# A change to a kernel

A Trainium2 kernel in raw Bass. Each change is traced through the code before it is run; then its result is given, and at the end why.

## The inputs

From the reference program:

~~~python
kernel_name = 'mk_xattn_ffn_d2_seqx_r4_2155e6'
~~~

The reference program's inputs, by name, type and shape:

~~~text
x: float32 [8, 256, 256]
ctx_1024: float32 [8, 256, 256]
mask_Bx1x1xS2_ff0: float32 [8, 1, 1, 256]
L0_xattn_cq_w: float32 [256, 256]
L0_xattn_cq_b: float32 [256]
L0_xattn_ck_w: float32 [256, 256]
L0_xattn_ck_b: float32 [256]
L0_xattn_cv_w: float32 [256, 256]
L0_xattn_cv_b: float32 [256]
L0_xattn_co_w: float32 [256, 256]
L0_xattn_co_b: float32 [256]
L0_xattn_co_g: float32 [256]
L0_xattn_co_be: float32 [256]
L0_xattn_sq_w: float32 [256, 256]
L0_xattn_sq_b: float32 [256]
L0_xattn_sk_w: float32 [256, 256]
L0_xattn_sk_b: float32 [256]
L0_xattn_sv_w: float32 [256, 256]
L0_xattn_sv_b: float32 [256]
L0_xattn_so_w: float32 [256, 256]
L0_xattn_so_b: float32 [256]
L0_xattn_so_g: float32 [256]
L0_xattn_so_be: float32 [256]
L0_xattn_fi_w: float32 [256, 1024]
L0_xattn_fi_b: float32 [1024]
L0_xattn_fo_w: float32 [1024, 256]
L0_xattn_fo_b: float32 [256]
L0_xattn_fo_g: float32 [256]
L0_xattn_fo_be: float32 [256]
L0_ffn_router_w: float32 [8, 256]
L0_ffn_router_b: float32 [8]
L0_ffn_experts_inter: float32 [7, 256, 1024]
L0_ffn_experts_out: float32 [7, 1024, 256]
L1_xattn_W_q: float32 [256, 256]
L1_xattn_b_q: float32 [256]
L1_xattn_W_k: float32 [256, 256]
L1_xattn_b_k: float32 [256]
L1_xattn_W_v: float32 [256, 256]
L1_xattn_b_v: float32 [256]
L1_xattn_W_o: float32 [256, 256]
L1_xattn_b_o: float32 [256]
L1_ffn_w_router: float32 [256]
L1_ffn_W1: float32 [256, 1024]
L1_ffn_b1: float32 [1024]
L1_ffn_W2: float32 [1024, 256]
L1_ffn_b2: float32 [256]
~~~

## The kernel

This version passes the check below. Parts that the changes do not touch are left out, as marked.

~~~python
from contextlib import ExitStack
import concourse.bass as bass
import numpy as np
from concourse import mybir
F32 = mybir.dt.float32
F32R = mybir.dt.float32r
U32 = mybir.dt.uint32
ACT = mybir.ActivationFunctionType
ALU = mybir.AluOpType
AX = mybir.AxisListType
P = 128
B, S, D, H = 8, 256, 256, 16
DH = D // H
NT = B * S // P
TB = S // P
KD = D // P
HG = H // 2
F = 1024
KF = F // P
NE = 7
CAP = B * S // 8
K_SELECT = S // 2
EPS = 1e-5
QSCALE = float(1.0 / np.sqrt(DH))
MASK_ROW = 3 * DH
MAX_ROW = MASK_ROW + 2
SROWS = MASK_ROW + 2
NA = 2 * B
NSET = 3
STEP, F_STEP, E_STEP, M_STEP = 8, 6, 7, 5
T_F0 = STEP * (NA + 1) + 6.5
T_E0 = T_F0 + F_STEP * (B - 1) + 23.5
T_C0 = T_E0 + E_STEP * NE + 21
T_M0 = T_C0 + STEP * (B - 1) + 18.5
(R_CV, R_CO, R_CG, R_CBE, R_SV, R_SO, R_SG, R_SBE, R_FO, R_FG, R_FBE) = range(11)
(R_LV, R_LO, R_B2, R_RT) = range(4)
SEMS = '''x_ld0 x_ld1 w_ld0 w_ld1 w_ld2 w_ld3 wraw_ld0 wraw_ld1 w_lo_s rowsF_ld rowsC_ld small_ld rowsA_ld mw_ld mask_in mask_out mask_zero zero_out
    ctx_ld ctx_hi_s x_ld2 mask_ld0 mask_ld1 mask_ld2 stk_k0 stk_k1 stk_k2 stk_q0 stk_q1 stk_q2 stk_m0 stk_m1 stk_m2
    ident_s zeros_s init_d init_p vext_s cols_s mask_s w0_hi w0_lo rw_done consts_s
    xn_var xn_ready h_ready ctx_ready hT_ps hT_hi_s hT_ready q_ps q_hi_s q_split k_ps k_hi_s k_split v_ps v_ready
    s_ps s_max mT_ps m_row st_ps exp_done pv_ps o_ev oT_ps o_norm aT_ps aT_hi_s aT_ready op_ps res_s ln_var resb_ready
    fT_ps fT_hi_s fT_ready fc1_ps gelu hid_hi hid_ready fc2_ps fres_s f_var f_sc f_nrm f_norm x_add f_var2 f_sc2 fh_ready
    lT_ps lT_hi_s lT_ready log_ps lg_done rt_e rt_exp rt_m cum_ps rt_idx scat
    ew_ld0 ew_ld1 ew_ld2 ew_ld3 xe_ld0 xe_ld1 xT_ps xT_s efc1_ps erelu efc2_ps y_ready st_y0 st_y1 kst_one
    gat_ld0 gat_ld1 gat_ld2 gat_ld3 comb_a comb_s xh_s score_s spread_s srow_ps onehot sel_ps selT_s ohT_ps ohT_s sig_t
    mfc1_ps mgelu mfc2_ps proc_s upd_ps x_out st_out dchain pchain'''.split()
class Chain:
    def __init__(self, eng, sem):
        self.eng, self.sem, self.n = eng, sem, 0
    def __call__(self, ins):
        self.n += 1
        ins.then_inc(self.sem, 1)
        self.eng.wait_ge(self.sem, self.n)
def side_by_side(*programs):
    waiting = [(next(p), n, p) for n, p in enumerate(programs)]
    while waiting:
        step, n, p = min(waiting, key=lambda w: w[:2])
        waiting.remove((step, n, p))
        try:
            waiting.append((next(p), n, p))
        except StopIteration:
            pass
def build(nc, x, ctxT, mask, wA, colA, rowA, fi, fo, fib, rw, rb, ein, eout, wC, colC, rowC, w1, w2, b1, out):
    moe_in = nc.dram_tensor("moe_in", [NE * CAP, D], F32, kind="Internal").ap()
    moe_out = nc.dram_tensor("moe_out", [NE * CAP + 1, D], F32, kind="Internal").ap()
    mask_dram = nc.dram_tensor("mask_dram", [B + 1, 2, HG, S], F32, kind="Internal").ap()
    x_t = x.rearrange("(t p) d -> p t d", p=P)
    out_t = out.rearrange("(t p) d -> p t d", p=P)
    scope = [ExitStack()]
    def sb(name, shape, dt=F32):
        return scope[-1].enter_context(nc.sbuf_tensor(name, shape, dt))
    def sem(name):
        return scope[0].enter_context(nc.semaphore(name))
    with scope[0] as root:
        ps = root.enter_context(nc.psum_tensor("ps", [P, 8 * 512], F32))
        S_PS, T_PS, PV_PS = ps[:, 0:1024], ps[:, 1024:2048], ps[:, 2048:2560]
        G = [ps[:, 2560 + 512 * i:3072 + 512 * i] for i in range(3)]
        xres = sb("xres", [P, NT, D])
        hres = sb("hres", [P, NT, D])
        lg = sb("lg", [P, NT, 8])
        ident = sb("ident", [P, P])
        half = sb("half", [P, 2])
        vext = [sb(f"vext{j}", [P, TB, H, 2 * DH]) for j in range(NSET)]
        probs = [sb(f"prob{r}", [P, 2, TB, S]) for r in range(4)]
        hT_hi, hT_lo = sb("hT_hi", [P, KD, S], F32R), sb("hT_lo", [P, KD, S], F32R)
        c_hi = [sb(f"c_hi{i}", [P, KD, S], F32R) for i in range(2)]
        c_lo = [sb(f"c_lo{i}", [P, KD, S], F32R) for i in range(2)]
        aT_hi, aT_lo = sb("aT_hi", [P, KD, S], F32R), sb("aT_lo", [P, KD, S], F32R)
        oext = sb("oext", [P, 4, S])
        attn = sb("attn", [P, TB, D])
        res = sb("res", [P, TB, D])
# ... lines 92 to 114 left out
        msum = sb("msum", [P, 8])
        wsel = sb("wsel", [P, NT, 2])
        slf = sb("slf", [P, NT, 2])
        slu = sb("slu", [P, NT, 2], U32)
        noop = sb("noop", [P, NT])
        red = sb("red", [P, NT])
        score = sb("score", [P, B, TB])
        sig = sb("sig", [P, B, TB])
        above = sb("above", [P, TB, 2])
        trank = sb("trank", [P, TB])
        def overlay(shapes):
            scope.append(ExitStack())
            tiles = [sb(*s) for s in shapes]
            scope.pop().close()
            return tiles
        KS = [P, HG, S]
# ... lines 131 to 148 left out
        W = [[(hi[:, i], lo[:, i]) for i in range(4)] for hi, lo in ((w0_hi, w0_lo), (w1_hi, w1_lo), (w0_hi, w0_lo))]
        fo_hi, fo_lo = (v[:].rearrange("p a k n -> p (a k n)").rearrange("p (k n) -> p k n", k=KF) for v in (w0_hi, w0_lo))
        sm = {k: sem(k) for k in SEMS}
        def mm3(pe, dst, lhs, rhs, first, last):
            pe.matmul(dst, lhs[0], rhs[0], start=first, stop=False)
            pe.matmul(dst, lhs[1], rhs[0], start=False, stop=False)
            return pe.matmul(dst, lhs[0], rhs[1], start=False, stop=last)
        def pe_project_T(pe, dst, w, src):
            for m in range(KD):
                for k in range(KD):
                    last = mm3(pe, dst[:, m * S:(m + 1) * S],
                               [v[:, k, m * P:(m + 1) * P] for v in w], [v[:, k, :] for v in src], k == 0, k == KD - 1)
            return last
        def pe_project(pe, dst, w, src):
            for t in range(TB):
                for k in range(KD):
                    last = mm3(pe, dst[:, t * D:(t + 1) * D],
                               [v[:, k, t * P:(t + 1) * P] for v in src], [v[:, k, :] for v in w], k == 0, k == KD - 1)
            return last
        def pe_transpose(pe, dst, src):
            for k in range(KD):
                for t in range(TB):
                    last = pe.transpose(dst[:, k * S + t * P:k * S + (t + 1) * P], src[:, t, k * P:(k + 1) * P], ident[:])
            return last
        def flat(v):
            return v.rearrange("p k s -> p (k s)")
        def hb(n):
            return hres[:, TB * (n % B):TB * (n % B) + TB, :]
        def xb(n):
            return xres[:, TB * (n % B):TB * (n % B) + TB, :]
        def used(n):
            return n // NSET + 1
        ITEMS = range(3 * B)
        CROSS, SELF, SECOND = 0, 1, 2
        def layer(n):
            return n // B
        def first_of(n):
            return 0 if n < NA else NA
        def end_of(n):
            return NA if n < NA else 3 * B
        def start_of(n):
            return STEP * n if n < NA else T_C0 + STEP * (n - NA)
        def k_bank(n):
            return G[0] if n else G[2]
        def score_pair(n, p):
            return T_PS if n == first_of(n) and p % 2 else S_PS
        PARTS = {"q": (q_parts[:, 0], q_parts[:, 0], q_parts[:, 1]), "k": (k_parts[:, 0], k_parts[:, 1], k_parts[:, 0])}
        def srows(n):
            return MASK_ROW if layer(n) == SECOND else SROWS
        def max_row(n):
            return MASK_ROW if layer(n) == SECOND else MAX_ROW
        def kv_start(n):
            return T_E0 + (n - NA + 5) * E_STEP if n in (NA, NA + 1) else start_of(n)
        def gbuf(f):
            return [probs[2 * (f % 2) + i][:].rearrange("p i t s -> p (i t s)") for i in range(2)]
        def hid(f):
            return qst[1 + f % 2], kst[1 + f % 2]
        def fT(f):
            return (hT_hi, hT_lo) if f % 2 == 0 else (c_hi[0], c_lo[0])
        LT = (c_hi[1], c_lo[1])
        def ffn_start(f):
            return T_F0 + F_STEP * f
        NCHUNK = 16
        T_CHUNK = [6 + 9 * i for i in range(8)] + [STEP * B + 30 + 9 * i for i in range(4)] + [T_E0 + 5 + 3 * i for i in range(4)]
        def chunk(i):
            if i < 4 or i >= 12:
                a, j = (1, i) if i < 4 else (2, i - 12)
                src = wA[4 + j] if i < 4 else wC[j]
                return src.rearrange("(k p) n -> p k n", p=P), flat(W[a][j][0]), flat(W[a][j][1]), QSCALE if j == 0 else 1.0
            if i < 8:
                k, half_n = (i - 4) // 2, slice(512 * (i % 2), 512 * (i % 2) + 512)
                return fi[k * P:(k + 1) * P, half_n], fi_hi[:, k, half_n], fi_lo[:, k, half_n], 1.0
            k = 2 * (i - 8)
            return fo[k * P:(k + 2) * P, :].rearrange("(k p) n -> p k n", p=P), flat(fo_hi[:, k:k + 2]), flat(fo_lo[:, k:k + 2]), 1.0
        GROUPS = [(0, 4), (4, 6), (6, 7), (7, 8)]
        def group_start(g):
            return ffn_start(GROUPS[g][1] - 1) + 15.5
        def tiles_of(g):
            return TB * GROUPS[g][0], TB * GROUPS[g][1]
        E_BUF = [0, 3, 1, 2, 0, 3, 0]
        E_USE = [E_BUF[:e].count(E_BUF[e]) for e in range(NE)]
        def expert_start(e):
            return T_E0 + E_STEP * e
        def e_weights(e):
            win, wout = ebuf[E_BUF[e]]
            return win[:].rearrange("p (k n) -> p k n", k=KD), wout[:].rearrange("p (k n) -> p k n", k=KF)
        XE = (attn, res)
        XT = [oext[:, 2 * i:2 * i + 2, :] for i in range(2)]
        YE = [flat(vext[0][:].rearrange("p t h e -> p t (h e)"))[:, 512 * i:512 * (i + 1)] for i in range(2)]
        def e_hidden(e):
            return [probs[2 * (e % 2) + i][:].rearrange("p i t s -> p (i t s)") for i in range(2)]
        def e_out(e):
            return PV_PS if e % 2 == 0 else G[2]
        def mod_start(i):
            return T_M0 + M_STEP * i
        RT = dict(wts=0, rank=128, rmask=256, tmp=384, valid=512, slotx=640, gt=768, eq=1280, pick=1792, part=1920)
        with nc.Block() as block:
            @block.sync
            def _(sp):
                def setup():
                    yield -100
                    sp.dma_start(xres[:, 0:TB, :], x_t[:, 0:TB, :]).then_inc(sm["x_ld0"], 16)
                    yield -98
                    for i in (1, 0):
                        sp.dma_start(w0_raw[i], wA[i].rearrange("(k p) n -> p k n", p=P)).then_inc(sm[f"w_ld{i}"], 16)
                    sp.dma_start(cols[:, 0:4, :], colA).then_inc(sm["cols_s"], 16)
                    sp.dma_start(cols[:, 4:6, :], colC).then_inc(sm["cols_s"], 16)
                    sp.dma_start(xres[:, TB:2 * TB, :], x_t[:, TB:2 * TB, :]).then_inc(sm["x_ld1"], 16)
                    sp.dma_start(w0_raw[2], wA[2].rearrange("(k p) n -> p k n", p=P)).then_inc(sm["w_ld2"], 16)
                    sp.dma_start(rows[:, 0:2, :], rowA[0:2].unsqueeze(0).to_broadcast([P, 2, D])).then_inc(sm["rowsA_ld"], 16)
                    sp.dma_start(w0_raw[3], wA[3].rearrange("(k p) n -> p k n", p=P)).then_inc(sm["w_ld3"], 16)
                    sp.dma_start(xres[:, 2 * TB:4 * TB, :], x_t[:, 2 * TB:4 * TB, :]).then_inc(sm["x_ld2"], 16)
                    yield 2
                    sp.dma_start(rows[:, 2:8, :], rowA[2:8].unsqueeze(0).to_broadcast([P, 6, D])).then_inc(sm["small_ld"], 16)
                    sp.dma_start(xres[:, 4 * TB:NT, :], x_t[:, 4 * TB:NT, :]).then_inc(sm["x_ld2"], 16)
                    sp.dma_start(fibc[:], fib).then_inc(sm["small_ld"], 16)
                    sp.dma_start(rbr[:], rb.to_broadcast([P, 8])).then_inc(sm["small_ld"], 16)
                    sp.dma_start(rw_raw[:], rw.rearrange("(k p) n -> p k n", p=P)).then_inc(sm["small_ld"], 16)
                    sp.dma_start(b1c[:], b1).then_inc(sm["small_ld"], 16)
                    yield 44
                    sp.wait_ge(sm["zeros_s"], 1)
                    for i in range(NE * CAP // P):
                        sp.dma_start(moe_in[i * P:(i + 1) * P, :], zeros[:]).then_inc(sm["zero_out"], 16)
                    sp.dma_start(moe_out[NE * CAP:NE * CAP + 1, :], zeros[0:1, :]).then_inc(sm["zero_out"], 16)
                    yield STEP * B + 32
                    sp.wait_ge(sm["h_ready"], B)
                    sp.dma_start(rows[:, R_CO:R_CBE + 1, :], rowA[R_FO:R_FBE + 1].unsqueeze(0).to_broadcast([P, 3, D])).then_inc(sm["rowsF_ld"], 16)
                    yield T_F0 + 8
                    sp.wait_ge(sm["h_ready"], NA)
                    sp.dma_start(rows[:, R_SV:R_SBE + 1, :], rowC.unsqueeze(0).to_broadcast([P, 4, D])).then_inc(sm["rowsC_ld"], 16)
                    yield T_E0 + 2
                    sp.wait_ge(sm["fc1_ps"], KF // 2 * B)
                    sp.dma_start(m1w[:], w1.rearrange("(k p) n -> p k n", p=P)).then_inc(sm["mw_ld"], 16)
                    sp.dma_start(m2w[:], w2.rearrange("(k p) n -> p k n", p=P)).then_inc(sm["mw_ld"], 16)
                def weights():
                    for i in range(NCHUNK):
                        yield T_CHUNK[i] - (8 if i < 12 else 3)
                        if i >= 2:
                            sp.wait_ge(sm["w_lo_s"], i - 1)
                        src = chunk(i)[0]
                        dst = wraw[i % 2][:] if 4 <= i < 8 else wraw[i % 2][:].rearrange("p (a n) -> p a n", a=KD)
                        sp.dma_start(dst, src).then_inc(sm[f"wraw_ld{i % 2}"], 16)
                def context(n):
                    yield kv_start(n) - 20 if n else -99
                    done = n if n < B else n - B
                    if done:
                        sp.wait_ge(sm["ctx_ready"], done)
                    sp.dma_start(ctx_raw[:], ctxT[n % B].rearrange("(k p) s -> p k s", p=P)).then_inc(sm["ctx_ld"], 16)
                def stack(n, which):
                    j = n % NSET
                    dst = qst[j] if which == "q" else kst[j]
                    for s in range(2):
                        for c in range(3):
                            sp.dma_start(dst[64 * s + DH * c:64 * s + DH * (c + 1), :, :].bitcast(F32), PARTS[which][c][:, s, :].bitcast(F32)).then_inc(sm[f"stk_{which}{j}"], 16)
                def stack_k(n):
                    j = n % NSET
                    yield kv_start(n) - 5 if n else -9
                    if n >= NA + NSET or NSET <= n < NA:
                        sp.wait_ge(sm["st_ps"], HG * (n - NSET + 1))
                    elif n >= NA:
                        sp.wait_ge(sm["kst_one"], n - NA + 1)
                    elif n:
                        sp.wait_ge(sm["init_p"], 2 * n)
                    else:
                        sp.wait_ge(sm["init_d"], 2)
                    sp.wait_ge(sm["k_split"], n + 1)
                    stack(n, "k")
                    if n < B + NSET:
# ... lines 317 to 323 left out
                def stack_q(n):
# ... lines 325 to 327 left out
                    if n >= NA + NSET or NSET <= n < NA:
                        sp.wait_ge(sm["st_ps"], HG * (n - NSET + 1))
                    elif n >= NA:
                        sp.wait_ge(sm["kst_one"], n - NA + 1)
                    elif n:
                        sp.wait_ge(sm["init_p"], 2 * n)
                    else:
# ... lines 335 to 341 left out
                def expert_weights(e):
                    yield (T_F0 + 2, T_F0 + 10, ffn_start(6) + 6, ffn_start(7) + 6, *(expert_start(k) + 7.5 for k in (0, 1, 4)))[e]
                    if e == 0:
                        sp.wait_ge(sm["st_ps"], HG * NA)
                    elif e == 1:
                        sp.wait_ge(sm["op_ps"], NA)
                    elif e < 4:
                        sp.wait_ge(sm["fc2_ps"], e + 5)
                    else:
# ... lines 351 to 354 left out
                def expert_tokens(e):
                    yield expert_start(e) - (4 if e < 2 else 8)
                    if e == 0:
                        sp.wait_ge(sm["scat"], 16 * 2 * NT)
                        sp.wait_ge(sm["x_add"], B)
                    if e >= 2:
                        sp.wait_ge(sm["xT_ps"], e - 1)
                    sp.dma_start(XE[e % 2][:], moe_in[e * CAP:(e + 1) * CAP, :].rearrange("(t p) d -> p t d", p=P)).then_inc(sm[f"xe_ld{e % 2}"], 16)
                def expert_store(e):
                    yield expert_start(e) + 7.8
                    sp.wait_ge(sm["y_ready"], e + 1)
                    sp.dma_start(moe_out[e * CAP:(e + 1) * CAP, :].rearrange("(t p) d -> p t d", p=P), YE[e % 2].rearrange("p (t d) -> p t d", t=TB)).then_inc(sm[f"st_y{e % 2}"], 16)
                def store(i):
                    yield mod_start(i) + 7
                    sp.wait_ge(sm["x_out"], i + 1)
                    sp.dma_start(out_t[:, TB * i:TB * (i + 1), :], xb(i)).then_inc(sm["st_out"], 16)
# ... lines 371 to 377 left out
            def _(pe):
                def source(n):
                    return (hT_hi, hT_lo) if layer(n) == SELF else (c_hi[n % 2], c_lo[n % 2])
                def queries(n):
# ... lines 382 to 385 left out
                    if n == NA:
                        pe.wait_ge(sm["k_split"], n + 2)
                    elif n in (1, NA + 1):
                        pe.wait_ge(sm["q_split"], n)
                    elif n:
                        pe.wait_ge(sm["k_split"], n)
                    if layer(n) == SELF:
# ... lines 393 to 398 left out
                    if n == 0:
                        pe.wait_ge(sm["w0_lo"], 2)
                    elif n == B:
                        pe.wait_ge(sm["w_lo_s"], 4)
                    pe_project_T(pe, G[0], W[layer(n)][0], (hT_hi, hT_lo)).then_inc(sm["q_ps"], 1)
                def keys_values(n):
                    t0, r = kv_start(n), n - first_of(n)
                    yield t0 - 7 if n else -15
                    if r >= 2:
                        pe.wait_ge(sm["m_row"], n - 1)
                    elif n == NA + 1:
                        pe.wait_ge(sm["k_split"], n)
                    elif n and n != NA:
                        pe.wait_ge(sm["q_split"], n + 1)
                    if layer(n) != SELF:
                        pe.wait_ge(sm["ctx_ready"], n + 1 if n < B else n - B + 1)
                    if n == 0:
                        pe.wait_ge(sm["w0_lo"], 1)
                    elif n == NA:
                        pe.wait_ge(sm["w_lo_s"], NCHUNK)
                    pe_project_T(pe, k_bank(n), W[layer(n)][1], source(n)).then_inc(sm["k_ps"], 1)
                    yield t0 - 4.7
                    if n == 0:
                        pe.wait_ge(sm["w0_lo"], 3)
                    elif n == NA:
                        pe.wait_ge(sm["xT_s"], 5)
                    elif n == NA + 1:
                        pe.wait_ge(sm["xT_s"], NE - 1)
                        pe.wait_ge(sm["v_ready"], n)
                    elif r <= 3:
                        pe.wait_ge(sm["v_ready"], n)
                    pe_project(pe, G[1], W[layer(n)][2], source(n)).then_inc(sm["v_ps"], 1)
                def attention(n):
                    j, t0, last_item = n % NSET, start_of(n), end_of(n)
                    for p in range(HG):
# ... lines 434 to 439 left out
                        if n == NA and p == 0:
                            pe.wait_ge(sm["erelu"], 2 * NE)
                        elif n != first_of(n) or p == HG:
                            pe.wait_ge(sm["s_max"], HG * n + p)
                        elif p >= 2:
                            pe.wait_ge(sm["s_max"], HG * n + p - 1)
                        for t in range(TB):
# ... lines 447 to 511 left out
                def ffn(f):
# ... lines 513 to 516 left out
                    if f == 0:
                        pe.wait_ge(sm["m_row"], NA - 1)
                    elif f == 1:
                        pe.wait_ge(sm["m_row"], NA)
                    pe_transpose(pe, G[0], hb(f)).then_inc(sm["fT_ps"], 1)
                    for i, pair in enumerate((S_PS, T_PS)):
                        yield t0 - 3 + 1.5 * i
                        if i == 0:
                            pe.wait_ge(sm["fT_ready"], f + 1)
                        if f:
                            pe.wait_ge(sm["gelu"], KF * (f - 1) + 4 * (i + 1))
                        elif i == 0:
                            pe.wait_ge(sm["w_lo_s"], 8)
                            pe.wait_ge(sm["s_max"], HG * NA)
# ... lines 531 to 584 left out
                def expert(e):
# ... lines 586 to 589 left out
                    if e == 0:
                        pe.wait_ge(sm["lT_ready"], B)
                    elif e >= 5:
                        pe.wait_ge(sm["v_ready"], NA + e - 4)
                    else:
                        pe.wait_ge(sm["xT_s"], e)
                    pe_transpose(pe, G[1], XE[e % 2]).then_inc(sm["xT_ps"], 1)
                    for i, pair in enumerate((S_PS, T_PS)):
                        yield t0 + 1.7 * i
                        if i == 0:
# ... lines 600 to 610 left out
                    for t in range(TB):
                        for k in range(KF):
                            yield t0 + 3.4 + 1.7 * t
                            if t == 0 and k % 4 == 0:
                                pe.wait_ge(sm["erelu"], 2 * e + k // 4 + 1)
                                if k == 0 and e == 0:
                                    pe.wait_ge(sm["fres_s"], B)
                                elif k == 0 and e == 1:
                                    pe.wait_ge(sm["rt_idx"], len(GROUPS))
                                elif k == 0:
                                    pe.wait_ge(sm["y_ready"], e - 1)
                            last = pe.matmul(dst[:, t * D:(t + 1) * D], hidden[k // 4][:, (k % 4) * S + t * P:(k % 4) * S + (t + 1) * P],
# ... lines 623 to 635 left out
                    yield t0 - 3
                    pe.wait_ge(sm["onehot"], i + 1)
                    if i:
                        pe.wait_ge(sm["selT_s"], i)
                    else:
                        pe.wait_ge(sm["s_max"], HG * 3 * B)
                    for k in range(KD):
                        for t in range(TB):
                            last = pe.matmul(S_PS[:, k * P:(k + 1) * P], hb(i)[:, t, k * P:(k + 1) * P], oh[:, t, :], start=(t == 0), stop=(t == TB - 1))
                    last.then_inc(sm["sel_ps"], 1)
                    if i:
                        pe.wait_ge(sm["ohT_s"], i)
                    for t in range(TB):
                        last = pe.transpose(S_PS[:, 512 + t * P:512 + (t + 1) * P], oh[:, t, :], ident[:])
                    last.then_inc(sm["ohT_ps"], 1)
                    yield t0
                    pe.wait_ge(sm["selT_s"], i + 1)
                    if i == 0:
                        pe.wait_ge(sm["mw_ld"], 32)
                        pe.wait_ge(sm["exp_done"], HG * 3 * B)
                    for m in range(KF):
                        if i and m % 4 == 0:
                            pe.wait_ge(sm["mgelu"], KF * (i - 1) + m + 4)
                        for k in range(KD):
                            last = pe.matmul(T_PS[:, m * P:(m + 1) * P], m1w[:, k, m * P:(m + 1) * P], selT[:, k, :], start=(k == 0), stop=(k == KD - 1))
                        if m % 4 == 3:
                            last.then_inc(sm["mfc1_ps"], 1)
                    yield t0 + 2.5
                    if i:
                        pe.wait_ge(sm["x_out"], i)
                    else:
                        pe.wait_ge(sm["o_ev"], 4 * 3 * B)
                    for k in range(KF):
                        pe.wait_ge(sm["mgelu"], KF * i + k + 1)
                        last = pe.matmul(PV_PS[:, 0:D], mg[:, i % 2, k, :], m2w[:, k, :], start=(k == 0), stop=(k == KF - 1))
                    last.then_inc(sm["mfc2_ps"], 1)
                    yield t0 + 5.2
                    pe.wait_ge(sm["proc_s"], i + 1)
                    pe.wait_ge(sm["ohT_s"], i + 1)
                    for t in range(TB):
                        last = pe.matmul(PV_PS[:, t * D:(t + 1) * D], ohT[:, t, :], proc[:], start=True, stop=True)
                    last.then_inc(sm["upd_ps"], 1)
                side_by_side(*(queries(n) for n in ITEMS), *(keys_values(n) for n in ITEMS), *(attention(n) for n in ITEMS),
                             *(ffn(f) for f in range(B)), *(route(g) for g in range(len(GROUPS))), *(expert(e) for e in range(NE)),
                             *(mod(i) for i in range(B)))
            @block.scalar
            def _(act):
                def setup():
                    yield -100
                    act.dma_start(mrow, mask).then_inc(sm["mask_in"], 16)
                    yield -96
                    act.wait_ge(sm["ctx_ld"], 16)
                    act.activation(c_hi[0][:], ctx_raw[:], ACT.Copy).then_inc(sm["ctx_hi_s"], 1)
                    for i, at in ((1, -95), (0, -94), (2, -60), (3, -30)):
                        yield at
                        act.wait_ge(sm[f"w_ld{i}"], 16)
                        act.activation(w0_hi[:, i], w0_raw[i], ACT.Copy, scale=QSCALE if i == 0 else 1.0).then_inc(sm["w0_hi"], 1)
                def mask_rows():
                    yield -93
                    act.wait_ge(sm["mask_s"], 1)
                    for c in range(2):
                        act.dma_start(mask_dram[0:B, c], mhl[:, c, :].bitcast(F32).unsqueeze(1).to_broadcast([B, HG, S])).then_inc(sm["mask_out"], 16)
                    yield -20
                    act.wait_ge(sm["zeros_s"], 1)
                    act.dma_start(mask_dram[B], zeros[0:2, :].unsqueeze(1).to_broadcast([2, HG, S])).then_inc(sm["mask_zero"], 16)
                def high(n, which, at):
                    part, col, bank = (q_parts, 2 * layer(n), G[0]) if which == "q" else (k_parts, 2 * layer(n) + 1, k_bank(n))
                    yield at
                    if n == 0 and which == "k":
                        act.wait_ge(sm["cols_s"], 35)
                    if n == NA and which == "k":
                        act.wait_ge(sm["rt_idx"], len(GROUPS))
                    act.wait_ge(sm[f"{which}_ps"], n + 1)
                    if n:
                        act.wait_ge(sm[f"stk_{which}{(n - 1) % NSET}"], 96 * used(n - 1))
                    for m in range(KD):
                        last = act.activation(part[:, 0, m, :], bank[:, m * S:(m + 1) * S], ACT.Identity, bias=cols[:, col, m:m + 1])
                    last.then_inc(sm[f"{which}_hi_s"], 1)
                def queries(n):
                    t0 = start_of(n)
                    yield t0 - 11.6
                    act.wait_ge(sm["hT_ps"], n + 1)
                    act.activation(flat(hT_hi[:]), G[0], ACT.Copy).then_inc(sm["hT_hi_s"], 1)
                    yield from high(n, "q", t0 - 9.4)
                def attention(n):
                    t0 = start_of(n)
                    for p in range(HG):
                        yield t0 + 11.6 + p
                        act.wait_ge(sm["st_ps"], HG * n + p + 1)
                        if n == NA and p < 4:
                            act.wait_ge(sm["efc2_ps"], NE)
                        if HG * n + p >= 4:
                            act.wait_ge(sm["pv_ps"], (HG * n + p - 4) // 2 + 1)
                        act.activation(probs[p % 4][:].rearrange("p i t s -> p (i t s)"), T_PS, ACT.Exp).then_inc(sm["exp_done"], 1)
                        if p in (3, 5, 7):
                            yield from evacuate(n, (p - 3) // 2)
                    yield from evacuate(n, 3)
                    yield t0 + 24
                    act.wait_ge(sm["aT_ps"], n + 1)
                    act.activation(flat(aT_hi[:]), G[1], ACT.Copy).then_inc(sm["aT_hi_s"], 1)
                def evacuate(n, u):
                    yield start_of(n) + (14.65, 16.65, 18.65, 20.2)[u]
                    act.wait_ge(sm["pv_ps"], 4 * n + u + 1)
                    if u == 0 and n:
                        act.wait_ge(sm["oT_ps"], 2 * n)
                    act.activation(oext[:, u, :], PV_PS[:, S * (u % 2):S * (u % 2 + 1)], ACT.Copy).then_inc(sm["o_ev"], 1)
                def apply(dst, src, i):
                    for t in range(TB):
                        last = act.activation(dst[:, t, :], src[:, t, :], ACT.Identity, bias=nmr[i][:, t:t + 1], scale=rstd[i][:, t:t + 1])
                    return last
# ... lines 746 to 775 left out
                def route(g):
                    yield group_start(g) + 0.5
                    a, b = tiles_of(g)
                    act.wait_ge(sm["rt_e"], g + 1)
                    act.activation(rt[:, RT["wts"] + 8 * a:RT["wts"] + 8 * b], rt[:, RT["tmp"] + 8 * a:RT["tmp"] + 8 * b], ACT.Exp).then_inc(sm["rt_exp"], 1)
                def expert(e):
# ... lines 782 to 786 left out
                    act.activation(flat(XT[e % 2]), G[1], ACT.Copy).then_inc(sm["xT_s"], 1)
                    for i, pair in enumerate((S_PS, T_PS)):
                        yield t0 + 1.8 + 1.7 * i
                        act.wait_ge(sm["efc1_ps"], 2 * e + i + 1)
                        if e >= 2:
                            act.wait_ge(sm["efc2_ps"], e - 1)
                        elif e:
                            act.wait_ge(sm["hid_ready"], 2 * B)
                        act.activation(hidden[i], pair, ACT.Relu).then_inc(sm["erelu"], 1)
# ... lines 796 to 820 left out
            def _(gp):
# ... lines 822 to 870 left out
                def router_weights():
                    yield 20
                    gp.wait_ge(sm["small_ld"], 80)
                    ch(gp.tensor_copy(rw_hi[:], rw_raw[:]))
                    gp.tensor_tensor(rw_lo[:], rw_raw[:], rw_hi[:].bitcast(F32), ALU.subtract).then_inc(sm["rw_done"], 1)
                def context(n):
                    yield kv_start(n) - 15
                    i, count = n % 2, n if n < B else n - B
                    gp.wait_ge(sm["ctx_ld"], 16 * (count + 1))
                    if n == NA:
                        gp.wait_ge(sm["fc1_ps"], KF // 2 * B)
                    elif n == NA + 1:
                        gp.wait_ge(sm["log_ps"], B)
                    elif n >= 2:
                        gp.wait_ge(sm["v_ps"], n - 1)
                    ch(gp.tensor_copy(c_hi[i][:], ctx_raw[:]))
                    gp.tensor_tensor(c_lo[i][:], ctx_raw[:], c_hi[i][:].bitcast(F32), ALU.subtract).then_inc(sm["ctx_ready"], 1)
                def power(i):
                    ch(gp.tensor_tensor(rstd[i][:], var[i][:], half[:], ALU.pow))
                def normed(dst, src, i):
                    for t in range(TB):
                        last = gp.tensor_scalar(dst[:, t, :], src[:, t, :], mv[i][:, t, 0:1], rstd[i][:, t:t + 1], ALU.subtract, ALU.mult)
                    return last
                def spread_bias(i):
                    for t in range(TB):
                        last = gp.tensor_scalar(nmr[i][:, t:t + 1], mv[i][:, t, 0:1], -1.0, rstd[i][:, t:t + 1], ALU.mult, ALU.mult)
                    return last
                def affine(dst, src, g, be):
                    ch(gp.tensor_tensor(src, src, rows[:, g, :].unsqueeze(1).to_broadcast([P, TB, D]), ALU.mult))
                    return gp.tensor_tensor(dst, src, rows[:, be, :].unsqueeze(1).to_broadcast([P, TB, D]), ALU.add)
                def add_row(dst, row):
                    return gp.tensor_tensor(dst, dst, rows[:, row, :].unsqueeze(1).to_broadcast([P, TB, D]), ALU.add)
                def attention(n):
# ... lines 904 to 916 left out
                    else:
                        if n == 0:
                            gp.wait_ge(sm["rowsA_ld"], 16)
                        elif n == B:
                            gp.wait_ge(sm["small_ld"], 80)
                        gp.wait_ge(sm["hT_ps"], n + 1)
# ... lines 923 to 953 left out
                def scatter(g):
                    a, b = tiles_of(g)
                    for t in range(a, b):
                        yield group_start(g) + 4 + 0.6 * (t - a)
                        if t == a:
                            gp.wait_ge(sm["rt_idx"], g + 1)
                            gp.wait_ge(sm["fh_ready"], GROUPS[g][1])
                            gp.wait_ge(sm["zero_out"], 16 * (NE * CAP // P + 1))
                        for r in range(2):
                            gp.indirect_dma_start(moe_in, bass.IndirectOffsetOnAxis(ap=slu[:, t, r:r + 1], axis=0), hres[:, t, :], None,
                                                  bounds_check=NE * CAP - 1, oob_is_err=False).then_inc(sm["scat"], 16)
                def gather(b):
                    yield T_E0 + E_STEP * NE + 2 + 0.5 * b if b < 2 else start_of(NA + b - 2) - 16.9
                    if b == 0:
                        gp.wait_ge(sm["st_y0"], 16 * 4)
                        gp.wait_ge(sm["st_y1"], 16 * 3)
                    if b >= 4:
                        gp.wait_ge(sm["comb_s"], b - 3)
                    for t in range(TB):
                        for r in range(2):
                            gp.indirect_dma_start(gat[:, b % 4, t, r, :], None, moe_out, bass.IndirectOffsetOnAxis(ap=slu[:, TB * b + t, r:r + 1], axis=0),
                                                  bounds_check=NE * CAP, oob_is_err=False).then_inc(sm[f"gat_ld{b % 4}"], 16)
                def mod(i):
                    yield mod_start(i) - 7
                    gp.wait_ge(sm["score_s"], i + 1)
                    if i:
                        gp.wait_ge(sm["srow_ps"], i)
                    else:
                        gp.wait_ge(sm["comb_s"], B)
                    gp.tensor_copy(spread[:], score[:, i].unsqueeze(2).to_broadcast([P, TB, P])).then_inc(sm["spread_s"], 1)
                side_by_side(setup(), weights(), router_weights(), *(context(n) for n in ITEMS if n and layer(n) != SELF), *(attention(n) for n in ITEMS),
                             *(ffn(f) for f in range(B)), *(scatter(g) for g in range(len(GROUPS))), *(gather(b) for b in range(B)),
                             *(mod(i) for i in range(B)))
            @block.vector
            def _(dve):
                ch = Chain(dve, sm["dchain"])
                def setup():
                    yield -100
                    dve.memset(kst[0][:].bitcast(F32), 1.0).then_inc(sm["init_d"], 1)
                    yield -96
                    dve.wait_ge(sm["ctx_hi_s"], 1)
                    dve.tensor_tensor(c_lo[0][:], ctx_raw[:], c_hi[0][:].bitcast(F32), ALU.subtract).then_inc(sm["ctx_ready"], 1)
                    yield -93
                    dve.wait_ge(sm["cols_s"], 32)
                    for i in (0, 2, 4):
                        dve.tensor_scalar(cols[:, i, :], cols[:, i, :], QSCALE, None, ALU.mult).then_inc(sm["cols_s"], 1)
                def mask_rows():
                    yield -94.5
                    dve.wait_ge(sm["mask_in"], 16)
                    ch(dve.tensor_scalar(mrow, mrow, -3.0e38, None, ALU.max))
                    ch(dve.tensor_copy(mhl[:, 0, :], mrow))
                    dve.tensor_tensor(mhl[:, 1, :], mrow, mhl[:, 0, :].bitcast(F32), ALU.subtract).then_inc(sm["mask_s"], 1)
                def first_weights():
                    for count, (i, at) in enumerate(((1, -95), (0, -94), (2, -60), (3, -30))):
                        yield at
                        dve.wait_ge(sm["w0_hi"], count + 1)
                        dve.scalar_tensor_tensor(w0_lo[:, i], w0_raw[i], QSCALE if i == 0 else 1.0, w0_hi[:, i].bitcast(F32),
                                                 ALU.mult, ALU.subtract).then_inc(sm["w0_lo"], 1)
                def second_stacks():
                    for e, j in ((2, 1), (3, 2), (6, 0)):
                        yield expert_start(e) + 8
                        dve.wait_ge(sm["efc2_ps"], e + 1)
                        dve.memset(kst[j][:].bitcast(F32), 1.0).then_inc(sm["kst_one"], 1)
                    yield T_C0 + 9
                    dve.wait_ge(sm["st_y0"], 16 * 4)
                    dve.wait_ge(sm["st_y1"], 16 * 3)
                    ch(dve.memset(vext[0][:], 1.0))
                def stats(src, i):
                    for t in range(TB):
                        last = dve.bn_stats(bn[i][:, t, :], src[:, t, :])
                    ch(last)
                    for t in range(TB):
                        last = dve.bn_aggr(mv[i][:, t, :], bn[i][:, t, :])
                    ch(last)
                    return dve.tensor_scalar(var[i][:], mv[i][:, :, 1], EPS, None, ALU.add)
                def low(dst_hi, dst_lo, bank):
                    return dve.tensor_tensor(flat(dst_lo[:]), bank, flat(dst_hi[:]).bitcast(F32), ALU.subtract)
                def split(n, which, at):
                    part, col, bank = (q_parts, 2 * layer(n), G[0]) if which == "q" else (k_parts, 2 * layer(n) + 1, k_bank(n))
                    yield at
                    if n == 0 and which == "k":
                        dve.wait_ge(sm["cols_s"], 35)
                    dve.wait_ge(sm[f"{which}_hi_s"], n + 1)
                    for m in range(KD):
                        last = dve.scalar_tensor_tensor(part[:, 1, m, :], bank[:, m * S:(m + 1) * S], cols[:, col, m:m + 1],
                                                        part[:, 0, m, :].bitcast(F32), ALU.add, ALU.subtract)
                    last.then_inc(sm[f"{which}_split"], 1)
                def queries(n):
                    t0 = start_of(n)
                    if layer(n) != SELF:
                        yield (-97, -25)[n] if n < 2 else t0 - 18
                        if n < 2:
                            dve.wait_ge(sm[f"x_ld{n}"], 16)
                        elif n in (2, 4):
                            dve.wait_ge(sm["x_ld2"], 8 * n)
                        if n:
                            dve.wait_ge(sm["xn_ready"], n if n < B else n - B)
                        if layer(n) == SECOND:
                            dve.wait_ge(sm["comb_s"], n - NA + 1)
                        stats(xb(n), 0).then_inc(sm["xn_var"], 1)
                    yield t0 - 11.2
                    dve.wait_ge(sm["hT_hi_s"], n + 1)
                    low(hT_hi, hT_lo, G[0]).then_inc(sm["hT_ready"], 1)
                    yield from split(n, "q", t0 - 8.8)
                def values(n):
                    yield kv_start(n) - 4
                    j = n % NSET
                    dve.wait_ge(sm["v_ps"], n + 1)
                    if n == 0:
                        dve.wait_ge(sm["rowsA_ld"], 16)
                    if n == B:
                        dve.wait_ge(sm["small_ld"], 80)
                    if n == NA:
                        dve.wait_ge(sm["rowsC_ld"], 16)
                    if n >= NSET:
                        dve.wait_ge(sm["pv_ps"], 4 * (n - NSET + 1))
                    else:
                        dve.wait_ge(sm["vext_s"], n + 1)
                    for t in range(TB):
                        last = dve.tensor_tensor(vext[j][:, t, :, 0:DH], G[1][:, t * D:(t + 1) * D].rearrange("p (h d) -> p h d", d=DH),
                                                 rows[:, R_SV if layer(n) else R_CV, :].rearrange("p (h d) -> p h d", d=DH), ALU.add)
                    last.then_inc(sm["v_ready"], 1)
                def attention(n):
                    j, t0 = n % NSET, start_of(n)
                    for p in range(HG):
                        yield t0 + 0.5 + p
                        dve.wait_ge(sm["s_ps"], HG * n + p + 1)
                        dve.tensor_reduce(nmax[n % 2][:, :, :, p].rearrange("p t s -> p s t"), score_pair(n, p).rearrange("p (s t k) -> p s t k", s=2, t=TB),
                                          AX.X, ALU.max, negate=True).then_inc(sm["s_max"], 1)
                    yield t0 + 8.9
                    dve.wait_ge(sm["mT_ps"], n + 1)
                    if n:
                        dve.wait_ge(sm[f"stk_m{(n - 1) % NSET}"], 32 * used(n - 1))
                    dve.tensor_copy(m_hi[:], G[0][0:H, 0:S]).then_inc(sm["m_row"], 1)
                    yield t0 + 22
                    for t in range(TB):
                        dve.wait_ge(sm["oT_ps"], 2 * n + t + 1)
                        grp = G[1 + t].rearrange("p (g s e) -> p g s e", s=2, e=2 * DH)
                        ch(dve.reciprocal(rsum[:, t, :].rearrange("p (g s) -> p g s", s=2), grp[:, :, :, DH]))
                        last = dve.tensor_tensor(attn[:, t, :].rearrange("p (s g d) -> p g s d", s=2, g=HG), grp[:, :, :, 0:DH],
                                                 rsum[:, t, :].rearrange("p (g s) -> p g s", s=2).unsqueeze(3).to_broadcast([P, HG, 2, DH]), ALU.mult)
                    last.then_inc(sm["o_norm"], 1)
                    yield t0 + 24.4
                    dve.wait_ge(sm["aT_hi_s"], n + 1)
                    low(aT_hi, aT_lo, G[1]).then_inc(sm["aT_ready"], 1)
                    yield t0 + 27.6
                    dve.wait_ge(sm["op_ps"], n + 1)
                    dve.wait_ge(sm["resb_ready"], n + 1 if n < NA else n + B + 1)
# ... lines 1102 to 1152 left out
                def route(g):
# ... lines 1154 to 1156 left out
                    def field(name):
                        return rt[:, RT[name] + 8 * a:RT[name] + 8 * b].rearrange("p (t e) -> p t e", e=8)
                    def square(name):
                        return rt[:, RT[name]:RT[name] + 64 * nt].rearrange("p (t e f) -> p t e f", e=8, f=8)
                    def by_rank(name):
                        return rt[:, RT[name]:RT[name] + 16 * nt].rearrange("p (t r e) -> p t r e", r=2, e=8)
# ... lines 1163 to 1165 left out
                    if g == 0:
                        dve.wait_ge(sm["stk_q0"], 96 * used(NA - 1))
                        dve.wait_ge(sm["stk_k0"], 96 * used(NA - 1))
                        dve.wait_ge(sm["consts_s"], 6)
                        ch(dve.memset(rt[:, RT["valid"]:RT["valid"] + 128], 0.0))
# ... lines 1171 to 1203 left out
                def expert(e):
                    yield expert_start(e) + 7.2
                    dve.wait_ge(sm["efc2_ps"], e + 1)
                    if e >= 2:
                        dve.wait_ge(sm[f"st_y{e % 2}"], 16 * (e // 2))
                    dve.tensor_copy(YE[e % 2], e_out(e)).then_inc(sm["y_ready"], 1)
                def keep(b):
                    yield T_E0 + 2 + 5 * b
                    if b == 0:
                        dve.wait_ge(sm["fh_ready"], B)
                    for t in range(TB * b, TB * b + TB):
                        last = dve.scalar_tensor_tensor(xres[:, t, :], hres[:, t, :], noop[:, t:t + 1], xres[:, t, :], ALU.mult, ALU.add)
                    ch(last)
                def combine(b):
                    yield start_of(NA + b) - 20.4
                    dve.wait_ge(sm[f"gat_ld{b % 4}"], 64 * (b // 4 + 1))
                    for r in range(2):
                        if r:
                            yield start_of(NA + b) - 19.4
                            dve.wait_ge(sm["comb_a"], b + 1)
                        for t in range(TB):
                            tile = TB * b + t
                            last = dve.scalar_tensor_tensor(xres[:, tile, :], gat[:, b % 4, t, r, :], wsel[:, tile, r:r + 1], xres[:, tile, :], ALU.mult, ALU.add)
                        last.then_inc(sm["comb_a" if r == 0 else "comb_s"], 1)
                def mod(i):
# ... lines 1229 to 1257 left out
def kernel(**inputs):
# ... lines 1259 to 1263 left out
    def head_cols(w):
        return w.reshape(-1, 2, HG, DH).transpose(0, 1, 3, 2).reshape(w.shape)
    def head_col_bias(v):
        return v.reshape(2, HG, DH).transpose(2, 1, 0).reshape(P, 2)
    def col(v):
        return v.reshape(-1, P).T
# ... lines 1270 to 1288 left out
    for name, v in data.items():
        v = _np.ascontiguousarray(v)
        arrays[f"in_{name}"] = v
        args.append(nc.dram_tensor(f"in_{name}", v.shape, _mybir.dt.from_np(v.dtype), kind="ExternalInput").ap())
    args.append(nc.dram_tensor("out_0", (B * S, D), F32, kind="ExternalOutput").ap())
# ... lines 1294 to 1297 left out
~~~

## The check

Each version is built for the chip and then run in the instruction-level simulator with its race detector on. The run must end, and the outputs must be finite and agree with the reference within bounds. A version can fail by a data race, a semaphore race, a deadlock, NaN or inf, wrong values, a read of memory that it has not written, or a refusal by the build. The simulator fills memory that was never written with NaN and refuses most reads of bytes that still belong to an earlier tile.

## Change 1, to the kernel above

~~~diff
--- before.py
+++ after.py
@@ -35,7 +35,7 @@
 (R_CV, R_CO, R_CG, R_CBE, R_SV, R_SO, R_SG, R_SBE, R_FO, R_FG, R_FBE) = range(11)
 (R_LV, R_LO, R_B2, R_RT) = range(4)
 SEMS = '''x_ld0 x_ld1 w_ld0 w_ld1 w_ld2 w_ld3 wraw_ld0 wraw_ld1 w_lo_s rowsF_ld rowsC_ld small_ld rowsA_ld mw_ld mask_in mask_out mask_zero zero_out
-    ctx_ld ctx_hi_s x_ld2 mask_ld0 mask_ld1 mask_ld2 stk_k0 stk_k1 stk_k2 stk_q0 stk_q1 stk_q2 stk_m0 stk_m1 stk_m2
+    ctx_ld ctx_hi_s x_ld2 x_ld3 mask_ld0 mask_ld1 mask_ld2 stk_k0 stk_k1 stk_k2 stk_q0 stk_q1 stk_q2 stk_m0 stk_m1 stk_m2
     ident_s zeros_s init_d init_p vext_s cols_s mask_s w0_hi w0_lo rw_done consts_s
     xn_var xn_ready h_ready ctx_ready hT_ps hT_hi_s hT_ready q_ps q_hi_s q_split k_ps k_hi_s k_split v_ps v_ready
     s_ps s_max mT_ps m_row st_ps exp_done pv_ps o_ev oT_ps o_norm aT_ps aT_hi_s aT_ready op_ps res_s ln_var resb_ready
@@ -258,9 +258,10 @@
                     sp.dma_start(rows[:, 0:2, :], rowA[0:2].unsqueeze(0).to_broadcast([P, 2, D])).then_inc(sm["rowsA_ld"], 16)
                     sp.dma_start(w0_raw[3], wA[3].rearrange("(k p) n -> p k n", p=P)).then_inc(sm["w_ld3"], 16)
                     sp.dma_start(xres[:, 2 * TB:4 * TB, :], x_t[:, 2 * TB:4 * TB, :]).then_inc(sm["x_ld2"], 16)
-                    yield 2
+                    yield -6.4
+                    sp.dma_start(xres[:, 4 * TB:NT, :], x_t[:, 4 * TB:NT, :]).then_inc(sm["x_ld3"], 16)
+                    yield 10.5
                     sp.dma_start(rows[:, 2:8, :], rowA[2:8].unsqueeze(0).to_broadcast([P, 6, D])).then_inc(sm["small_ld"], 16)
-                    sp.dma_start(xres[:, 4 * TB:NT, :], x_t[:, 4 * TB:NT, :]).then_inc(sm["x_ld2"], 16)
                     sp.dma_start(fibc[:], fib).then_inc(sm["small_ld"], 16)
                     sp.dma_start(rbr[:], rb.to_broadcast([P, 8])).then_inc(sm["small_ld"], 16)
                     sp.dma_start(rw_raw[:], rw.rearrange("(k p) n -> p k n", p=P)).then_inc(sm["small_ld"], 16)
@@ -686,7 +687,7 @@
                     yield -96
                     act.wait_ge(sm["ctx_ld"], 16)
                     act.activation(c_hi[0][:], ctx_raw[:], ACT.Copy).then_inc(sm["ctx_hi_s"], 1)
-                    for i, at in ((1, -95), (0, -94), (2, -60), (3, -30)):
+                    for i, at in ((1, -95), (0, -94), (2, -11), (3, -3)):
                         yield at
                         act.wait_ge(sm[f"w_ld{i}"], 16)
                         act.activation(w0_hi[:, i], w0_raw[i], ACT.Copy, scale=QSCALE if i == 0 else 1.0).then_inc(sm["w0_hi"], 1)
@@ -1004,7 +1005,7 @@
                     ch(dve.tensor_copy(mhl[:, 0, :], mrow))
                     dve.tensor_tensor(mhl[:, 1, :], mrow, mhl[:, 0, :].bitcast(F32), ALU.subtract).then_inc(sm["mask_s"], 1)
                 def first_weights():
-                    for count, (i, at) in enumerate(((1, -95), (0, -94), (2, -60), (3, -30))):
+                    for count, (i, at) in enumerate(((1, -95), (0, -94), (2, -10.9), (3, -3))):
                         yield at
                         dve.wait_ge(sm["w0_hi"], count + 1)
                         dve.scalar_tensor_tensor(w0_lo[:, i], w0_raw[i], QSCALE if i == 0 else 1.0, w0_hi[:, i].bitcast(F32),
@@ -1044,8 +1045,10 @@
                         yield (-97, -25)[n] if n < 2 else t0 - 18
                         if n < 2:
                             dve.wait_ge(sm[f"x_ld{n}"], 16)
-                        elif n in (2, 4):
-                            dve.wait_ge(sm["x_ld2"], 8 * n)
+                        elif n == 2:
+                            dve.wait_ge(sm["x_ld2"], 16)
+                        elif n == 4:
+                            dve.wait_ge(sm["x_ld3"], 16)
                         if n:
                             dve.wait_ge(sm["xn_ready"], n if n < B else n - B)
                         if layer(n) == SECOND:
~~~

### Trace

1. Hunks in order.
 - SEMS gains the name `x_ld3`.
 - SP `setup`: the load of `xres[:, 4*TB:NT]` moves from step 2 to step -6.4 and increments `x_ld3` instead of `x_ld2`. The five `small_ld` loads move from step 2 to 10.5.
 - Scalar `setup`: the copies into `w0_hi[:, 2]` and `w0_hi[:, 3]` move from -60 and -30 to -11 and -3.
 - Vector `first_weights`: the matching `w0_lo` writes move to -10.9 and -3.
 - Vector `queries`: n=2 waits `x_ld2` for 16, n=4 waits `x_ld3` for 16.

2. Does the new name exist and fit? `sm = {k: sem(k) for k in SEMS}` creates it. The ten rows now hold 18+16+11+15+17+17+11+15+16+9 = 145 names, against the 256 semaphores on the core, of which some are reserved. `sm["x_ld3"]` resolves, and no buffer is added.

3. Values of the x semaphores. `x_ld2` receives one DMA of 16, for tiles 4..7, which are items 2 and 3. `x_ld3` receives one DMA of 16, for tiles 8..15, items 4 to 7. By hand:
 - n=2 waits `x_ld2` >= 16, which is its final value; n=3 follows on the same queue.
 - n=4 waits `x_ld3` >= 16, also final; n=5, 6 and 7 follow on the same queue.
 - n=16 and above takes neither branch, and its data arrived long before.

 The DMA page warns that a count shared by two DMAs in flight can be met by a mixture of both. Each x count now has one DMA, so that mixture cannot arise. Formerly n=4 waited 8*4 = 32; no printed line still asks `x_ld2` for more than 16.

4. Does any other engine touch tiles 8..15 before the x_ld3 wait? The printed readers are `stats(xb(n), 0)`, `keep` and `combine`, and the gpsimd normalisation works from `xn_var`, incremented after stats. The moved DMA writes the buffer that it wrote before. `xres` is allocated with `sb` at root and is not made by `overlay`. Nothing printed writes these tiles between -6.4 and 2.

5. Can the moved x load be blocked? SP before -6.4 has `context(1)` at -12, waiting `ctx_ready` 1, which vector step -96 supplies. In the printed lines it also has `stack_k(0)` at -9, waiting `init_d` 2 and `k_split` 1. K of item 0 needs `w0_lo` 1 (step -95) and `ctx_ready` 1, not w2 or w3. The load has no wait of its own, and its consumer is vector step 32-18 = 14. No cycle.

6. Do the `small_ld` loads still precede their readers? The sum is rows[2:8], fibc, rbr, rw_raw and b1c: 5*16 = 80, equal to every printed wait. The first wait is gpsimd `router_weights` at step 20. Rows R_CG and R_CBE of item 0 are read by the closing affine, whose lines are left out. That work follows `op_ps`, which vector awaits at step 27.6, so gpsimd likely reaches it after its own wait at 20. Rows 0 and 1 arrive through `rowsA_ld`, unchanged. Layer SELF reads R_SV behind `small_ld` 80.

7. Could gpsimd at 20 wait for SP at 10.5 while SP waits for gpsimd later than 20? SP before 10.5 holds `context(2)` at -4 (`ctx_ready` 2, gpsimd -7), `stack_k(1)` at 3 (`k_split` 2), `context(3)` at 4 (`ctx_ready` 3, gpsimd at 1, which needs `v_ps` 1), and chunks 0 and 1 at -2 and 7 without waits. All suppliers lie before 20. The order is acyclic as far as printed.

8. Weight 2 through the queues. Scalar: -11.6 copies G[0] to hT_hi, -11 waits `w_ld2` and increments `w0_hi` to 3, -9.4 runs high q. Vector: -11.2 hT_lo, -10.9 waits `w0_hi` 3 and raises `w0_lo` to 3, -8.8 split q. PE: V of item 0 at -4.7 waits `w0_lo` 3. Increment order is still i=1,0,2,3, so the value 3 still names W_v. Queries of item 0 wait `w0_lo` 2, which is done at -94. Neither move puts a supplier behind its waiter: scalar -11 itself waits only on a DMA.

9. Weight 3. Scalar at -3 follows `queries(1)` at -3.6, which needs `hT_ps` 2 from PE. PE gets there after V of item 0, fed at -10.9, and after q_split 1 at -8.8. Vector before -3 has `values(0)` at -4 (`v_ps` 1) and `queries(1)` at -3.2 (`hT_hi_s` 2 from scalar -3.6). Then vector -3 waits `w0_hi` 4 from scalar -3, which waits only `w_ld3`. No loop. The PE output projection of item 0 sits in left-out lines, but it needs `aT_ready` from vector step 24.4. That instruction is later on the in-order vector queue than -3, and its inputs come through waits on vector results such as `o_norm`.

10. Does the longer life of `w0_raw[2]` and `w0_raw[3]` meet a writer? Their placement is in left-out lines 131 to 148. SP's chunk 0 at -2 writes `wraw[0]` with no wait on `w0_lo`, and would collide if `wraw` shared bytes with `w0_raw[3]`. The old order was indirect: vector -30 came before `k_split`, which `stack_k(0)` awaits. That implication is gone. No printed line shows such sharing.
 - If the raw weights sat in `probs`, exp at 11.6 follows `st_ps`. The stack scores need the max row from vector 8.9, later than -3.
 - If they sat in `hres`, the gpsimd normalisation would write it before -3.
 - Gpsimd `context(1)` at -7 writes c_hi[1], with no wait of its own on these reads.

 This stays the open risk.

11. Weighing. The semaphore values agree, the queues stay acyclic, and the late small loads are covered by the wait at 20. The riskiest new access is the vector read of `w0_raw[3]` at -3. The printed overlays show no writer before it, and the result is closed for the PE by `w0_lo` and the later vector steps. A pass is expected, with a data race through a hidden overlay as the main alternative.

Verdict before the run: it passes the check (chance of passing: 77 in 100).

### Result

The version passed the check.

## Why change 1 passed

A near version failed with a semaphore race:

~~~text
SemaphoreRace: SP (I-84) increments semaphore 120:x_ld2 from 16 to 32 and is not ordered after DVE (I-9869)'s wait for it >= 16, which can be met by SP (I-62) (incremented it to 16) and also by this update: on hardware the wait may pass after either.
~~~

From that version to this one:

~~~diff
--- before.py
+++ after.py
@@ -36,5 +36,5 @@
 (R_LV, R_LO, R_B2, R_RT) = range(4)
 SEMS = '''x_ld0 x_ld1 w_ld0 w_ld1 w_ld2 w_ld3 wraw_ld0 wraw_ld1 w_lo_s rowsF_ld rowsC_ld small_ld rowsA_ld mw_ld mask_in mask_out mask_zero zero_out
-    ctx_ld ctx_hi_s x_ld2 mask_ld0 mask_ld1 mask_ld2 stk_k0 stk_k1 stk_k2 stk_q0 stk_q1 stk_q2 stk_m0 stk_m1 stk_m2
+    ctx_ld ctx_hi_s x_ld2 x_ld3 mask_ld0 mask_ld1 mask_ld2 stk_k0 stk_k1 stk_k2 stk_q0 stk_q1 stk_q2 stk_m0 stk_m1 stk_m2
     ident_s zeros_s init_d init_p vext_s cols_s mask_s w0_hi w0_lo rw_done consts_s
     xn_var xn_ready h_ready ctx_ready hT_ps hT_hi_s hT_ready q_ps q_hi_s q_split k_ps k_hi_s k_split v_ps v_ready
@@ -260,5 +260,5 @@
                     sp.dma_start(xres[:, 2 * TB:4 * TB, :], x_t[:, 2 * TB:4 * TB, :]).then_inc(sm["x_ld2"], 16)
                     yield -6.4
-                    sp.dma_start(xres[:, 4 * TB:NT, :], x_t[:, 4 * TB:NT, :]).then_inc(sm["x_ld2"], 16)
+                    sp.dma_start(xres[:, 4 * TB:NT, :], x_t[:, 4 * TB:NT, :]).then_inc(sm["x_ld3"], 16)
                     yield 10.5
                     sp.dma_start(rows[:, 2:8, :], rowA[2:8].unsqueeze(0).to_broadcast([P, 6, D])).then_inc(sm["small_ld"], 16)
@@ -1046,6 +1046,8 @@
                         if n < 2:
                             dve.wait_ge(sm[f"x_ld{n}"], 16)
-                        elif n in (2, 4):
-                            dve.wait_ge(sm["x_ld2"], 8 * n)
+                        elif n == 2:
+                            dve.wait_ge(sm["x_ld2"], 16)
+                        elif n == 4:
+                            dve.wait_ge(sm["x_ld3"], 16)
                         if n:
                             dve.wait_ge(sm["xn_ready"], n if n < B else n - B)
~~~

The fragile place is vector `queries(2)`, whose wait guards `stats(xb(2), 0)` at step 16 - 18 = -2. The change moves the load of `xres[:, 4 * TB:NT]` to -6.4, ahead of that step.

In the near version this load still incremented `x_ld2`, taking it from 16 to 32, while n=2 waited for 8 * 2 = 16. The message names exactly this. SP (I-62) can meet DVE (I-9869)'s wait, and so can SP (I-84), because nothing orders the second update after the wait or after the first update.

The new `.then_inc(sm["x_ld3"], 16)`, with separate waits for 16 at n=2 and n=4, leaves one DMA per semaphore. Only the load of items 2 and 3 can meet the first wait. The rule comes from the message. The DMA skill page gives the chip's side: engines finish separately, so increments of two DMAs in flight can together reach 16 before the first has landed, and stale `xres` could be read.

The starting kernel shared `x_ld2` too, but its second load stood at 2. Likely SP had by then waited for a vector result issued after -2, such as `q_split` for item 1 (vector step -0.8). The lines of `stack_q` that would show this are left out.

The trace in hindsight. The forecast was right. Step 3 decided it: one DMA per count, waits at the final values, no mixture possible. It did not show why the move to -6.4 made a cure such as the split necessary, since it never set that step against the n=2 wait at -2.

Step 4 is false in "The printed readers are `stats(xb(n), 0)`, `keep` and `combine`": `store` also reads `xb(i)`, late and behind `x_out`. The recount of 145 names and the total of 80 hold.

Step 10 guessed at the placement of the raw weights. Step 11 then says that "the printed overlays show no writer before it", but no call of `overlay` is printed, so that sentence rests on nothing shown. The pass settles, for the simulator, that no checked conflict arises there. Steps 6, 7 and 9 leaned partly on left-out lines, and the pass settles their deadlock doubts likewise.

To carry over. When a DMA that shares a semaphore with an earlier one is issued sooner, check whether the second increment is still ordered after each lower-valued wait, or after the increments that the wait counts; if it is ordered after neither, one cure is to give that wait a semaphore which only its own DMA increments.
